# Query rotary in the attention loop: half swap moved from the Vector engine to SBUF-to-SBUF DMAs, with Pool and Activation work reordered

A Trainium2 kernel in raw Bass, reviewed for correctness before it was run.

## The reference

~~~python
import numpy as np
import jax
import jax.numpy as jnp
def _softmax(x, axis=-1):
    return jax.nn.softmax(x, axis=axis)
def _gelu(x):
    return jax.nn.gelu(x, approximate=True)
def _silu(x):
    return jax.nn.silu(x)
def _sigmoid(x):
    return jax.nn.sigmoid(x)
def _layernorm(x, axis=-1, eps=1e-05):
    m = jnp.mean(x, axis=axis, keepdims=True)
    v = jnp.var(x, axis=axis, keepdims=True)
    return (x - m) / jnp.sqrt(v + eps)
def _scatter_add(tgt, idx, src, axis=0):
    return tgt.at[idx].add(src)
def _segment_sum(src, seg, n):
    return jax.ops.segment_sum(src, seg, n)
kernel_name = 'mk_macaron_d1_jaxref_r8_affb2e'
def setup_inputs(seed: int=0):
    np.random.seed(seed)
    _w = jnp.asarray
    def _L0_attn_setup():
        import jax, jax.numpy as jnp
        import numpy as np
        B, S, D = (1, 256, 512)
        H = 32
        QL = 192
        KVL = 64
        DN = 128
        DR = 64
        DV = 128
        BASE = 10000.0
        FACTOR = 40.0
        BFAST, BSLOW = (32.0, 1.0)
        OLD_CTX = 4096.0
        MSCALE = 1.0
        def _yarn_inv_freq():
            freqs = 1.0 / BASE ** (jnp.arange(0, DR, 2, dtype=jnp.float32) / DR)
            wavelengths = 2.0 * jnp.pi / freqs
            ramp = jnp.clip((wavelengths / OLD_CTX - BSLOW) / (BFAST - BSLOW), 0.0, 1.0)
            scale = 1.0 - ramp + ramp * FACTOR
            return (freqs / scale, MSCALE)
        def _apply_rope(x, inv_freq, mscale):
            seq = x.shape[-2]
            pos = jnp.arange(seq, dtype=jnp.float32)
            f = jnp.concatenate([pos[:, None] * inv_freq[None, :]] * 2, axis=-1)
            cos = jnp.cos(f) * mscale
            sin = jnp.sin(f) * mscale
            half = DR // 2
            x1, x2 = (x[..., :half], x[..., half:])
            c1, c2 = (cos[:, :half], cos[:, half:])
            s2 = sin[:, half:]
            return jnp.concatenate([x1 * c1 - x2 * s2, x1 * s2 + x2 * c2], axis=-1)
        key = jax.random.key(seed)
        ks = jax.random.split(key, 10)
        def glorot(k, shape):
            lim = np.sqrt(6.0 / (shape[0] + shape[1])).astype(np.float32)
            return jax.random.uniform(k, shape, jnp.float32, -lim, lim)
        return {'hidden_states': jax.random.normal(ks[0], (B, S, D), jnp.float32), 'w_q_down': glorot(ks[1], (D, QL)), 'w_q_up_nope': glorot(ks[2], (QL, H * DN)), 'w_q_up_rope': glorot(ks[3], (QL, H * DR)), 'w_kv_down': glorot(ks[4], (D, KVL)), 'w_k_rope': glorot(ks[5], (D, DR)), 'w_uk': glorot(ks[6], (H * DN, KVL)), 'w_uv': glorot(ks[7], (H * DV, KVL)), 'w_out': glorot(ks[8], (H * DV, D))}
    _L0_attn_in = _L0_attn_setup()
    def _L0_ffn_setup():
        import jax, jax.numpy as jnp
        import numpy as np
        SCALING = 16.0 / 8.0
        GAMMA = 1.0
        EPS = 1e-12
        key = jax.random.key(seed)
        ks = jax.random.split(key, 8)
        B, T, H, O = (4, 256, 512, 512)
        E_tot, E_act, r = (16, 4, 8)
        return {'x': jax.random.normal(ks[0], (B, T, H), jnp.float32), 'W_base': jax.random.normal(ks[1], (O, H), jnp.float32) * 0.02, 'b_base': jax.random.normal(ks[2], (O,), jnp.float32) * 0.02, 'lora_A': jax.random.normal(ks[3], (E_tot, r, H), jnp.float32) * 0.02, 'lora_B': jax.random.normal(ks[4], (E_tot, O, r), jnp.float32) * 0.02, 'router_W': jax.random.normal(ks[5], (E_tot, H), jnp.float32) * 0.02, 'router_b': jax.random.normal(ks[6], (E_tot,), jnp.float32) * 0.02, 'domain_prior': jax.random.uniform(ks[7], (E_tot,), jnp.float32), 'active': jnp.arange(E_act, dtype=jnp.int32)}
    _L0_ffn_in = _L0_ffn_setup()
    _d = {'L0_attn_hidden_states': _L0_attn_in['hidden_states'], 'L0_attn_w_q_down': _L0_attn_in['w_q_down'], 'L0_attn_w_q_up_nope': _L0_attn_in['w_q_up_nope'], 'L0_attn_w_q_up_rope': _L0_attn_in['w_q_up_rope'], 'L0_attn_w_kv_down': _L0_attn_in['w_kv_down'], 'L0_attn_w_k_rope': _L0_attn_in['w_k_rope'], 'L0_attn_w_uk': _L0_attn_in['w_uk'], 'L0_attn_w_uv': _L0_attn_in['w_uv'], 'L0_attn_w_out': _L0_attn_in['w_out'], 'L0_ffn_W_base': _L0_ffn_in['W_base'], 'L0_ffn_b_base': _L0_ffn_in['b_base'], 'L0_ffn_lora_A': _L0_ffn_in['lora_A'], 'L0_ffn_lora_B': _L0_ffn_in['lora_B'], 'L0_ffn_router_W': _L0_ffn_in['router_W'], 'L0_ffn_router_b': _L0_ffn_in['router_b'], 'L0_ffn_domain_prior': _L0_ffn_in['domain_prior'], 'L0_ffn_active': _L0_ffn_in['active']}
    _x0 = _d['L0_attn_hidden_states']
    _d['L0_attn_hidden_states'] = jax.random.normal(jax.random.fold_in(jax.random.key(seed), 1), (4, 512, 512), dtype=_x0.dtype)
    del _x0
    return _d
def reference(L0_attn_hidden_states, L0_attn_w_q_down, L0_attn_w_q_up_nope, L0_attn_w_q_up_rope, L0_attn_w_kv_down, L0_attn_w_k_rope, L0_attn_w_uk, L0_attn_w_uv, L0_attn_w_out, L0_ffn_W_base, L0_ffn_b_base, L0_ffn_lora_A, L0_ffn_lora_B, L0_ffn_router_W, L0_ffn_router_b, L0_ffn_domain_prior, L0_ffn_active):
    def _L0_attn_ref(hidden_states, w_q_down, w_q_up_nope, w_q_up_rope, w_kv_down, w_k_rope, w_uk, w_uv, w_out):
        import jax, jax.numpy as jnp
        import numpy as np
        B, S, D = (1, 256, 512)
        H = 32
        QL = 192
        KVL = 64
        DN = 128
        DR = 64
        DV = 128
        BASE = 10000.0
        FACTOR = 40.0
        BFAST, BSLOW = (32.0, 1.0)
        OLD_CTX = 4096.0
        MSCALE = 1.0
        def _yarn_inv_freq():
            freqs = 1.0 / BASE ** (jnp.arange(0, DR, 2, dtype=jnp.float32) / DR)
            wavelengths = 2.0 * jnp.pi / freqs
            ramp = jnp.clip((wavelengths / OLD_CTX - BSLOW) / (BFAST - BSLOW), 0.0, 1.0)
            scale = 1.0 - ramp + ramp * FACTOR
            return (freqs / scale, MSCALE)
        def _apply_rope(x, inv_freq, mscale):
            seq = x.shape[-2]
            pos = jnp.arange(seq, dtype=jnp.float32)
            f = jnp.concatenate([pos[:, None] * inv_freq[None, :]] * 2, axis=-1)
            cos = jnp.cos(f) * mscale
            sin = jnp.sin(f) * mscale
            half = DR // 2
            x1, x2 = (x[..., :half], x[..., half:])
            c1, c2 = (cos[:, :half], cos[:, half:])
            s2 = sin[:, half:]
            return jnp.concatenate([x1 * c1 - x2 * s2, x1 * s2 + x2 * c2], axis=-1)
        b, s, _ = hidden_states.shape
        c_q = hidden_states @ w_q_down
        q_nope = (c_q @ w_q_up_nope).reshape(b, s, H, DN).transpose(0, 2, 1, 3)
        q_rope = (c_q @ w_q_up_rope).reshape(b, s, H, DR).transpose(0, 2, 1, 3)
        c_kv = hidden_states @ w_kv_down
        k_rope = (hidden_states @ w_k_rope)[:, None]
        inv_freq, mscale = _yarn_inv_freq()
        q_rope = _apply_rope(q_rope, inv_freq, mscale)
        k_rope = _apply_rope(k_rope, inv_freq, mscale)
        wuk = w_uk.reshape(H, DN, KVL)
        q_lat = jnp.einsum('bhsd,hdr->bhsr', q_nope, wuk)
        scores = jnp.einsum('bhsr,btr->bhst', q_lat, c_kv) + jnp.einsum('bhsd,btd->bhst', q_rope, k_rope[:, 0])
        scores = scores / jnp.sqrt(jnp.float32(DN + DR))
        causal = jnp.tril(jnp.ones((s, s), dtype=bool))
        scores = jnp.where(causal, scores, jnp.finfo(scores.dtype).min)
        probs = jax.nn.softmax(scores, axis=-1)
        out_lat = jnp.einsum('bhst,btr->bhsr', probs, c_kv)
        wuv = w_uv.reshape(H, DV, KVL)
        out = jnp.einsum('bhsr,hdr->bhsd', out_lat, wuv)
        out = out.transpose(0, 2, 1, 3).reshape(b, s, H * DV)
        return out @ w_out
    def _L0_ffn_ref(x, W_base, b_base, lora_A, lora_B, router_W, router_b, domain_prior, active):
        import jax, jax.numpy as jnp
        import numpy as np
        SCALING = 16.0 / 8.0
        GAMMA = 1.0
        EPS = 1e-12
        y = jnp.einsum('bth,oh->bto', x, W_base) + b_base
        A = lora_A[active]
        Bm = lora_B[active]
        z = jnp.einsum('bth,erh->bter', x, A)
        contribs = jnp.einsum('bter,eor->bteo', z, Bm) * SCALING
        logits = jnp.einsum('bth,eh->bte', x, router_W) + router_b
        logits = logits[..., active]
        prior = domain_prior[active]
        alpha = jax.nn.softmax(jnp.log(prior + EPS) + logits / GAMMA, axis=-1)
        return y + jnp.einsum('bteo,bte->bto', contribs, alpha)
    x = L0_attn_hidden_states
    x = x + 0.5 * _L0_ffn_ref(_layernorm(x, axis=-1), L0_ffn_W_base, L0_ffn_b_base, L0_ffn_lora_A, L0_ffn_lora_B, L0_ffn_router_W, L0_ffn_router_b, L0_ffn_domain_prior, L0_ffn_active)
    x = x + _L0_attn_ref(_layernorm(x, axis=-1), L0_attn_w_q_down, L0_attn_w_q_up_nope, L0_attn_w_q_up_rope, L0_attn_w_kv_down, L0_attn_w_k_rope, L0_attn_w_uk, L0_attn_w_uv, L0_attn_w_out)
    x = x + 0.5 * _L0_ffn_ref(_layernorm(x, axis=-1), L0_ffn_W_base, L0_ffn_b_base, L0_ffn_lora_A, L0_ffn_lora_B, L0_ffn_router_W, L0_ffn_router_b, L0_ffn_domain_prior, L0_ffn_active)
    return x
_drawn_inputs = setup_inputs
def setup_inputs(seed=0):
    import zlib
    import numpy as np
    out = dict(_drawn_inputs(seed))
    spreads = {}
    factors = {'L0_attn_w_q_down': 4.698,
     'L0_attn_w_q_up_nope': 8.0,
     'L0_attn_w_q_up_rope': 4.882,
     'L0_attn_w_k_rope': 4.86,
     'L0_attn_w_uk': 8.0,
     'L0_ffn_b_base': 3.144,
     'L0_ffn_router_W': 6.679,
     'L0_ffn_router_b': 184.647,
     'L0_ffn_domain_prior': 200.0}
    for name, (base, spread) in spreads.items():
        noise = np.random.default_rng([zlib.crc32(name.encode()), seed]).standard_normal(out[name].shape)
        drawn = base * np.exp(spread * noise) if base else spread * noise
        out[name] = jnp.asarray(drawn.astype(out[name].dtype))
    for name, factor in factors.items():
        out[name] = (out[name] * factor).astype(out[name].dtype)
    return out
~~~

## The kernel before

This version passed the check below.

Parts that the change does not touch are left out, as marked.

~~~python
from contextlib import ExitStack
import numpy as np
import concourse.bass as bass
from concourse import mybir
F32 = mybir.dt.float32
F32R = mybir.dt.float32r
BF16 = mybir.dt.bfloat16
I32 = mybir.dt.int32
ALU = mybir.AluOpType
ACT = mybir.ActivationFunctionType
AX = mybir.AxisListType.X
P = 128
NB, S, D = 4, 512, 512
ST = S // P
KC = D // P
H = 32
QL, KVL, DN, DR, DV = 192, 64, 128, 64, 128
HD = KVL + DR
HALF = DR // 2
NE, R = 4, 8
NZ = NE * R
EPS_LN = 1e-5
EPS_PRIOR = 1e-12
LORA_SCALE = 16.0 / 8.0
SCORE_SCALE = float(np.float32(1.0) / np.sqrt(np.float32(DN + DR)))
MASKED = -1e30
HIGHEST = 3e38
PAIRS = H // 2
STEPS = 3 * ST
FIRST, DOWN = ST, 2 * ST
OH = D // 2
W0 = OH + NZ + NE
WB = W0 + OH
DC = QL + KVL + DR
UNITS = 5
BODY_PAIRS = 4
BODY = UNITS * BODY_PAIRS
BODIES = PAIRS // BODY_PAIRS
MEMBERS = (
# ... lines 40 to 45 left out
RING = 4
T_LAG = 3
PV_SLOT = 3
HEAD_BLOCKS = 11
PT_BLOCKS = 2 * HEAD_BLOCKS
OUT_SLOT = {1: 0, 4: 1}
OUT_SLOT_TAIL = {1: 0, 2: 1}
TAIL = UNITS + 1
ACT_BANKS = (0, 2, 4)
SLOTS_OUT = 4
ACT_COPIES = (1, 1, 2, 2, 3)
DVE_COPIES = (0, 1, 1, 2, 2)
_INS = ["L0_attn_hidden_states", "L0_attn_w_q_down", "L0_attn_w_q_up_nope", "L0_attn_w_q_up_rope",
# ... lines 59 to 74 left out
def build(nc, hidden, w_q_down, w_q_up_nope, w_q_up_rope, w_kv_down, w_k_rope, w_uk, w_uv, w_out,
          W_base, b_base, lora_A, lora_B, router_W, router_b, domain_prior, active,
          rope_cos, rope_sin, rope_cosT, rope_sinT, out):
    with ExitStack() as ctx:
        def sem(name):
            return ctx.enter_context(nc.semaphore(name))
# ... lines 81 to 176 left out
        Y = [ctx.enter_context(nc.psum_tensor(f"Y{i}", [P, 2, 512], F32)) for i in range(2)]
        XZ = [ctx.enter_context(nc.psum_tensor(f"XZ{i}", [P, 2, 512], F32)) for i in range(2)]
        X, Z = [xz[:, 0, :] for xz in XZ], [xz[:, 1, :] for xz in XZ]
# ... lines 180 to 208 left out
        FOLDS_FIRST = (8,)
        FOLDS = {8: ((9,), (10,)), 9: ((11,), (12,)), 10: ((13,), (14,)), 11: ((15,), ())}
# ... lines 211 to 224 left out
        z_ps, logit_set, max_set, logit_exp_set = sem("z_ps"), sem("logit_set"), sem("max_set"), sem("logit_exp_set")
        sum_inv_set, alpha_set, za_set = sem("sum_inv_set"), sem("alpha_set"), sem("za_set")
        zT_ps, zT_hi_set, zT_lo_set = sem("zT_ps"), sem("zT_hi_set"), sem("zT_lo_set")
        y_done, x_updated, z_static = sem("y_done"), sem("x_updated"), sem("z_static")
        x_out = [sem(f"x_out{t}") for t in range(ST)]
        down_ps, down_set, k_cos_set, k_rot_set = sem("down_ps"), sem("down_set"), sem("k_cos_set"), sem("k_rot_set")
        ckT_ps, ckT_hi, ckT_lo = sem("ckT_ps"), sem("ckT_hi"), sem("ckT_lo")
        scores_ps, neg_max_set, prob_set = sem("scores_ps"), sem("neg_max_set"), sem("prob_set")
        inv_sum_set, prob_scaled, probT_done = sem("inv_sum_set"), sem("prob_scaled"), sem("probT_done")
        probT_by_act, probT_by_dve = sem("probT_by_act"), sem("probT_by_dve")
        pv_done = sem("pv_done")
        oT_hi_set, oT_lo_set = sem("oT_hi_set"), sem("oT_lo_set")
        q_done, q_rot_set, q_sum_set = sem("q_done"), sem("q_rot_set"), sem("q_sum_set")
        qT_hi_set, qT_lo_set = sem("qT_hi_set"), sem("qT_lo_set")
        turns_in, turns_one = sem("turns_in"), sem("turns_one")
        y_ps, y_added = sem("y_ps"), sem("y_added")
        GROUPS_0, GROUPS = 3, 2 + ST
        ORDER = (FIRST, FIRST + 1, FIRST + 2, FIRST + 3, DOWN, 0, DOWN + 1, 1, DOWN + 2, DOWN + 3, 2, 3)
        ORDER_BANKS = (XZ[1], Y[1], Y[0], XZ[1], Y[1], Y[0], XZ[1], Y[1], XZ[1], Y[0], Y[1], Y[0])
        LAST_ORDER = tuple(range(ST))
        MIXED = len(ORDER)
        def place_of(b, s):
            return s if isinstance(b, int) else ORDER.index(s)
        def ffn_of(b, s):
            return s if isinstance(b, int) else (s + FIRST) % DOWN
        def tile_of(b, s):
            return 12 * b + 8 + place_of(b, s)
        def ffn_tile_of(b, s):
            return 8 * b + 4 + ffn_of(b, s)
        def banks_of(b, s):
            if not isinstance(b, int):
                return ORDER_BANKS[ORDER.index(s)]
            if b < 0:
                return (Y[1], XZ[1])[s % 2]
            return (XZ[1], Y[1], Y[0])[s % 3]
        def x_tile(b, s):
            return x_next[s % ST][:] if s >= FIRST and not isinstance(b, int) else x_sb[:, s % ST, :]
        def attention(slot_work, tail):
            for g in range(BODIES):
                for u in range(BODY + (tail if g == BODIES - 1 else 0)):
                    slot_work(g, u)
        def known(g, u, least):
            return not isinstance(g, int) or BODY * g + u >= least
        def within(g, u, most):
            return not isinstance(g, int) or BODY * g + u <= most
        def output_group(g, p):
# ... lines 271 to 277 left out
        def probT_unit(v):
            k = v % UNITS
            if k == UNITS - 1:
                return probT[:].rearrange("p (h s) q -> p h s q", h=2)[:, :, 2:6:3, :]
            at = HEAD_BLOCKS * (k % 2) + k // 2
            return probT[:, at:at + 10:3, :]
        def bank_unit(v):
            if v % UNITS == UNITS - 1:
                return probT_ps[v % 2].rearrange("p (h s q) -> p h s q", h=2, s=2)
            return probT_ps[v % 2].rearrange("p (s q) -> p s q", s=4)
        def copy_probT(eng, do, b, g, v):
            pair = 16 * b + BODY_PAIRS * g + v // UNITS
            eng.wait_ge(probT_done, 80 * b + BODY * g + v + 1)
            if known(g, v, UNITS):
                eng.wait_ge(pv_done, pair)
            if eng.engine == nc.scalar.engine:
                do.activation(probT_unit(v), bank_unit(v), ACT.Copy).then_inc(probT_by_act, 1)
            else:
                do.tensor_copy(probT_unit(v), bank_unit(v)).then_inc(probT_by_dve, 1)
        EARLY, LATE = slice(0, 3 * P), slice(3 * P, S)
        FIRST_PARTS = ((0, EARLY), (1, EARLY), (0, LATE), (1, LATE))
        def q_index(b, n, head):
            return 32 * b + 2 + 2 * n + head
        SLOTS = UNITS * PAIRS
        LAST_PAIR = PAIRS - 1
        with nc.Block() as block:
            @block.sync
            def _(sp):
                def store(b, t, last):
                    sp.wait_ge(x_updated, 8 * b + 4 + (0 if last else ST) + t + 1)
                    sp.dma_start(out[bass.ds(b, 1), t * P:(t + 1) * P, :].rearrange("a p d -> (a p) d"),
                                 x_sb[:, t, :]).then_inc(x_out[t], 16)
                def move(b, t):
                    sp.wait_ge(x_out[t], 16 * (b + 1))
                    sp.dma_start(x_sb[:, t, :], x_next[t][:]).then_inc(x_moved[t // 2], 16)
                def sequence(b):
                    sp.wait_ge(scores_ps, SLOTS * (b + 1))
                    for t in range(ST):
                        sp.dma_start(x_next[t][:], hidden[bass.ds(b + 1, 1), t * P:(t + 1) * P, :]
                                     .rearrange("a p d -> (a p) d")).then_inc(x_in[t], 16)
                    for t in range(2):
                        store(b, t, False)
                        move(b, t)
                    for t in (2, 3):
                        store(b, t, False)
                    for t in (2, 3):
                        move(b, t)
                def load_out(r):
                    for j in range(SLOTS_OUT):
                        i = SLOTS_OUT * r + j
                        if not first(r):
# ... lines 329 to 339 left out
                def opening():
# ... lines 341 to 361 left out
                                 w_kv_down.rearrange("(c p) n -> p c n", p=P)).then_inc(down_in, 16)
                    sp.dma_start(down_nat[:, :, QL + KVL:DC],
                                 w_k_rope.rearrange("(c p) n -> p c n", p=P)).then_inc(down_in, 16)
                    sp.dma_start(nope_a[:, 16:32, :], w_q_up_nope[0:P, 16 * DN:32 * DN]
                                 .rearrange("q (h d) -> q h d", d=DN)).then_inc(nope_in[1], 16)
                    sp.dma_start(nope_b[:, 16:32, :], w_q_up_nope[P:QL, 16 * DN:32 * DN]
                                 .rearrange("q (h d) -> q h d", d=DN)).then_inc(nope_in[1], 16)
                    sp.dma_start(cos_sb[:], rope_cos).then_inc(tables_in, 16)
                    sp.dma_start(sin_sb[:], rope_sin).then_inc(tables_in, 16)
                    rounds(sp, PAIRS // SLOTS_OUT, load_out)
                    sp.dma_start(sinT[64:P, :], rope_sinT).then_inc(turns_in, 16)
                    for j in range(2):
                        sp.dma_start(cosT[64 + 32 * j:96 + 32 * j, :], rope_cosT).then_inc(turns_in, 16)
                opening()
                with loop(sp, 0, NB - 1) as b:
                    sequence(b)
                for t in range(ST):
                    store(NB - 1, t, True)
                for i in range(2):
                    sp.wait_ge(x_moved[i], 32 * (NB - 1) + 1)
                for t in range(ST):
                    sp.wait_ge(x_out[t], 16 * NB)
            @block.gpsimd
            def _(pool):
                def z_constants():
                    for i in range(2):
                        pad = ident[:, 0:2 * (63 - NZ)].rearrange("p (a z) -> p a z", a=2)
                        nc.gpsimd.tensor_tensor(za[i][:, :, NZ + 1:64], pad, pad, ALU.subtract)
                        nc.gpsimd.tensor_tensor(za[i][:, :, NZ], ones, ones, ALU.mult)
                        last = nc.gpsimd.tensor_tensor(zT_lo[i][:], ident[:], ident[:], ALU.subtract)
                    last.then_inc(z_static, 1)
                def rough_deviations(group, s, n):
# ... lines 394 to 399 left out
                def down_deviations(b, s):
                    d, at = 4 * b + s - DOWN, slice(s, s + 1)
                    group = GROUPS_0 + GROUPS * b + (1, 3, 4, 5)[s - DOWN]
                    rough_deviations(group, s, 1)
                    nc.gpsimd.tensor_tensor(shift[:, at], moments[:, at, 0], minus_one, ALU.mult).then_inc(down_newton_set, 1)
                    pool.wait_ge(rough_set, group + 1)
                    nc.gpsimd.tensor_tensor(newton[:, at], rough[:, at], rough[:, at], ALU.mult).then_inc(down_newton_set, 1)
                    pool.wait_ge(down_newton_set, 5 * d + 2)
                    nc.gpsimd.tensor_tensor(newton[:, at], newton[:, at], var_eps[:, at], ALU.mult).then_inc(down_newton_set, 1)
                    pool.wait_ge(down_newton_set, 5 * d + 3)
                    nc.gpsimd.tensor_tensor(newton[:, at], newton[:, at], minus_half, ALU.mult).then_inc(down_newton_set, 1)
                    pool.wait_ge(down_newton_set, 5 * d + 4)
                    nc.gpsimd.tensor_tensor(newton[:, at], newton[:, at], three_halves, ALU.add).then_inc(down_newton_set, 1)
                    pool.wait_ge(down_newton_set, 5 * d + 5)
                    nc.gpsimd.tensor_tensor(rstd[:, at], newton[:, at], rough[:, at], ALU.mult).then_inc(down_rstd_set, 1)
                    pool.wait_ge(down_rstd_set, d + 1)
                    nc.gpsimd.tensor_tensor(shift[:, at], shift[:, at], rstd[:, at], ALU.mult).then_inc(down_shift_set, 1)
                def q_sum(m, head, par, cols=slice(0, S)):
                    pool.wait_ge(q_rot_set, m + 1)
                    q, turned = q_sums[par][64:P, head, cols], q_turned[par][64:P, head, cols]
                    nc.gpsimd.tensor_tensor(q, q, turned, ALU.add).then_inc(q_sum_set, 1)
                    pool.wait_ge(q_sum_set, m + 1)
                def qT_low(m, head, par, cols=slice(0, S)):
                    pool.wait_ge(qT_hi_set, m + 1)
                    nc.gpsimd.tensor_tensor(qT_lo[par][:, head, cols], q_sums[par][:, head, cols],
                                            f32(qT_hi[par][:, head, cols]), ALU.subtract).then_inc(qT_lo_set, 1)
                def first_queries(b):
                    pool.wait_ge(down_shift_set, 4 * (b + 1))
                    m = q_index(b + 1, 0, 0)
                    for head in range(2):
                        q_sum(m + head, head, 0)
                        qT_low(m + head, head, 0)
                        if head == 0:
                            pool.wait_ge(qT_lo_set, m + 1)
                def opening_queries():
                    for j, (head, cols) in enumerate(FIRST_PARTS):
                        if j:
                            before, where = FIRST_PARTS[j - 1]
                            qT_low(j - 1, before, 0, where)
                            pool.wait_ge(qT_lo_set, j)
                        q_sum(j, head, 0, cols)
                    qT_low(3, 1, 0, LATE)
                def opening():
# ... lines 443 to 450 left out
                    pool.memset(three_halves, 1.5).then_inc(consts_set, 1)
                    pool.memset(cosT[0:64, :], 1.0).then_inc(turns_one, 1)
                    pool.wait_ge(ident_set, 2)
                    pool.affine_select(out=ident[:], in_=ident[:], compare_op=ALU.not_equal, fill=1.0, base=0,
# ... lines 455 to 473 left out
                def mixed_steps(b):
                    group = GROUPS_0 + GROUPS * b
                    rough_deviations(group, FIRST, ST)
                    pool.wait_ge(pv_done, PAIRS * (b + 1))
                    z_constants()
                    down_deviations(b, DOWN)
                    rough_deviations(group + 2, 0, ST)
                    for t in range(1, ST):
                        down_deviations(b, DOWN + t)
                    first_queries(b)
                def last_steps(b):
                    group = GROUPS_0 + GROUPS * b
                    rough_deviations(group, 0, 1)
                    z_constants()
                    rough_deviations(group + 1, 1, ST - 1)
                def attend(b):
                    def work(g, u):
                        k, p = u % UNITS, u // UNITS
                        if k < 4 and within(g, u, UNITS * LAST_PAIR - 1):
                            m = q_index(b, BODY_PAIRS * g + p + 1, k // 2)
                            if k % 2:
                                qT_low(m, k // 2, (p + 1) % 2)
                            else:
                                if known(g, u, 1):
                                    pool.wait_ge(prob_scaled, 80 * b + BODY * g + u)
                                else:
                                    pool.wait_ge(qT_lo_set, m)
                                q_sum(m, k // 2, (p + 1) % 2)
                        if within(g, u, SLOTS - 1):
                            n = 80 * b + BODY * g + u
                            pool.wait_ge(inv_sum_set, n + 1)
                            for m, (_, i, c) in enumerate(MEMBERS[u % UNITS]):
                                w = (i + 1) * P
                                last = nc.gpsimd.tensor_tensor(prob[u % RING][:, c:c + w], prob[u % RING][:, c:c + w],
                                                               inv_sum[:, u % RING, m:m + 1].broadcast_to([P, w]),
                                                               ALU.mult)
                            last.then_inc(prob_scaled, 1)
                    attention(work, 0)
                opening()
                with loop(pool, 0, NB - 1) as b:
                    attend(b)
                    mixed_steps(b)
                attend(NB - 1)
                last_steps(NB - 1)
            @block.tensor
            def _(pe):
                def transpose_x(b, s):
                    pe.wait_ge(xn_set, tile_of(b, s) + 1)
                    for c in range(KC):
                        last = nc.tensor.transpose(X[0][:, c * P:(c + 1) * P],
                                                   xn[place_of(b, s) % 2][:, c * P:(c + 1) * P], ident[:])
                    last.then_inc(xT_ps, 1)
                def wait_for_products(b, s):
# ... lines 527 to 637 left out
                def opening_queries():
                    pe.wait_ge(ckT_hi, ST - 1)
                    pe.wait_ge(ckT_lo, ST - 1)
                    for j, (head, cols) in enumerate(FIRST_PARTS):
# ... lines 642 to 645 left out
                        if j >= 2:
                            pe.wait_ge(q_rot_set, j - 1)
                        q_products(j, 0, head, qT_ps[head], cols)
                def opening():
# ... lines 650 to 653 left out
                    pe.wait_ge(gate_in, 16 * 2 * NE)
                    nc.tensor.matmul(gate_ps, cosT[0:1, 0:P], gate_row[:], start=True, stop=True).then_inc(gate_spread, 1)
                    pe.wait_ge(lora_lo_set, 1)
                    for s in range(FIRST, DOWN):
# ... lines 658 to 697 left out
                    for s in range(DOWN, STEPS):
                        if s == DOWN + 1:
                            pe.wait_ge(outw_lo, PAIRS // 2)
                        elif s >= DOWN + 2:
                            pe.wait_ge(ckT_hi, s - DOWN - 1)
# ... lines 703 to 716 left out
                    opening_queries()
                    pe.wait_ge(outw_hi, PAIRS)
                    pe.wait_ge(outw_lo, PAIRS)
                def steps(b, order):
                    for i, s in enumerate(order):
# ... lines 722 to 741 left out
                def last_steps(b):
                    transpose_x(b, 0)
                    steps(b, LAST_ORDER)
                def q_products(m, n, head, bank, cols=slice(0, S)):
                    hi, lo, rest = (w[:, 2 * n + head, :]
                                    for w in (wq1_hi, wq1_lo, wq2))
                    parts = ((hi, cq_hi[:, 0, cols]), (lo, cq_hi[:, 0, cols]), (hi, cq_lo[:, 0, cols]),
                             (rest, cq_hi[:, 1, cols]), (rest, cq_lo[:, 1, cols]))
                    for j, (w, c) in enumerate(parts):
                        last = nc.tensor.matmul(bank[:, cols], w, c, start=(j == 0), stop=(j == 4))
                    last.then_inc(q_done, 1)
                def scores(b, g, u):
                    n = 80 * b + BODY * g + u
                    if u % UNITS < 2:
                        pe.wait_ge(qT_lo_set, q_index(b, BODY_PAIRS * g + u // UNITS, u % UNITS) + 1)
                    if known(g, u, 2):
                        pe.wait_ge(prob_set, n - 1)
# ... lines 759 to 770 left out
                def transpose_probs(b, g, v):
                    pe.wait_ge(prob_scaled, 80 * b + BODY * g + v + 1)
                    if known(g, v, 2):
                        by_act, by_dve = bank_copies(b, g, v - 2)
# ... lines 775 to 819 left out
                def last_outputs(b):
                    two = PAIRS // 2 - 1
                    pe.wait_ge(y_added, 32 * b + 4 * two)
                    pe.wait_ge(oT_hi_set, 16 * b + PAIRS - 1)
                    pe.wait_ge(oT_lo_set, 16 * b + PAIRS - 1)
                    for t in range(ST - 1):
                        output_products(two, oT_buffer(PAIRS - 2), t, 0, last_out_ps[t])
                    pe.wait_ge(oT_hi_set, 16 * b + PAIRS)
                    pe.wait_ge(oT_lo_set, 16 * b + PAIRS)
                    for t in range(ST):
                        if t == ST - 1:
                            output_products(two, oT_buffer(PAIRS - 2), t, 0, last_out_ps[t])
                        output_products(two, oT_buffer(PAIRS - 1), t, 1, last_out_ps[t]).then_inc(y_ps, 1)
                        if t == 1 and not isinstance(b, int):
                            transpose_x(b, FIRST)
                def attend(b):
                    def work(g, u):
# ... lines 837 to 841 left out
                        if k in (0, 2) and queries:
                            m = q_index(b, n, k // 2)
                            if not known(g, u, 1):
                                pe.wait_ge(x_updated, 8 * b + 4)
                            pe.wait_ge(q_rot_set, m - 1)
                            q_products(m, n, k // 2, qT_ps[k // 2])
                        if k == PV_SLOT and known(g, u, UNITS):
# ... lines 849 to 862 left out
            def _(act):
# ... lines 864 to 966 left out
                def norm(b, s):
# ... lines 968 to 970 left out
                    elif i < FIRST:
                        act.wait_ge(shift_set, 2 * b + (2 if isinstance(b, int) and s else 1))
                    else:
                        act.wait_ge(shift_set, 2 * b + 2)
# ... lines 975 to 996 left out
                def last_steps(b):
                    steps(b, LAST_ORDER)
                    z_high(b, LAST_ORDER[-1])
                def qT_high(m, head, par, cols=slice(0, S)):
                    act.wait_ge(q_sum_set, m + 1)
                    nc.scalar.activation(qT_hi[par][:, head, cols], q_sums[par][:, head, cols],
                                         ACT.Copy).then_inc(qT_hi_set, 1)
                def oT_high(b, g, p):
                    q = p - 2
                    act.wait_ge(pv_done, 16 * b + BODY_PAIRS * g + q + 1)
                    if q % 2 == 0 and known(g, UNITS * q, 4 * UNITS):
                        act.wait_ge(y_ps, 32 * b + ST * ((BODY_PAIRS // 2) * g + q // 2 - 1))
                    elif q % 2 == 1 and known(g, UNITS * q, 3 * UNITS):
                        act.wait_ge(y_ps, 32 * b + ST * ((BODY_PAIRS // 2) * g + q // 2))
                    nc.scalar.activation(oT_hi[oT_buffer(q)][:], o_ps, ACT.Copy).then_inc(oT_hi_set, 1)
                def attend(b):
                    def work(g, u):
                        k, p = u % UNITS, u // UNITS
                        n1 = BODY_PAIRS * g + p + 1
                        queries = within(g, u, UNITS * LAST_PAIR - 1)
                        if k == 0 and known(g, u, 2 * UNITS):
                            oT_high(b, g, p)
                        if k in (2, 4) and queries:
                            qT_high(q_index(b, n1, k // 2 - 1), k // 2 - 1, (p + 1) % 2)
                        v = u - T_LAG
                        copies = known(g, u, T_LAG) and within(g, u, SLOTS - 1 + T_LAG) and v % UNITS in ACT_BANKS
                        if copies and k == 2:
                            copy_probT(act, nc.scalar, b, g, v)
                        if within(g, u, SLOTS - 1):
                            n = 80 * b + BODY * g + u
                            act.wait_ge(neg_max_set, n + 1)
                            if known(g, u, RING):
                                act.wait_ge(probT_done, n - RING + 1)
                            for m, (_, i, c) in enumerate(MEMBERS[k]):
                                w = (i + 1) * P
                                last = nc.scalar.activation(prob[u % RING][:, c:c + w], score_ps[u % 2][:, c:c + w],
                                                            ACT.Exp, bias=neg_max[:, u % RING, m:m + 1], scale=-1.0,
                                                            accum_out=row_sum[:, u % RING, m:m + 1])
                            last.then_inc(prob_set, 1)
                        if copies and k != 2:
                            copy_probT(act, nc.scalar, b, g, v)
                    attention(work, TAIL)
                opening()
                with loop(act, 0, NB - 1) as b:
                    attend(b)
                    mixed_steps(b)
                attend(NB - 1)
                last_steps(NB - 1)
            @block.vector
            def _(dve):
                def row_stats(b, s):
                    if s < DOWN and not isinstance(b, int) and s >= FIRST:
                        dve.wait_ge(x_in[s - FIRST], 16 * (b + 2))
                    nc.vector.bn_stats(stats[:, s % ST, :], x_tile(b, s)).then_inc(stats_set, 1)
                def row_moments(s):
                    return nc.vector.bn_aggr(moments[:, s, :], stats[:, s % ST, :])
                def deviations(group, s, n, roughs):
                    at = slice(s, s + n)
                    dve.wait_ge(rough_set, roughs)
                    nc.vector.tensor_tensor(newton[:, at], rough[:, at], rough[:, at], ALU.mult).then_inc(newton_set, 1)
                    dve.wait_ge(newton_set, 3 * group + 1)
                    nc.vector.tensor_tensor(newton[:, at], newton[:, at], var_eps[:, at], ALU.mult).then_inc(newton_set, 1)
                    dve.wait_ge(newton_set, 3 * group + 2)
                    nc.vector.tensor_scalar(newton[:, at], newton[:, at], -0.5, 1.5, ALU.mult, ALU.add).then_inc(newton_set, 1)
                    dve.wait_ge(newton_set, 3 * group + 3)
                    nc.vector.tensor_tensor(rstd[:, at], newton[:, at], rough[:, at], ALU.mult).then_inc(rstd_set, 1)
                    dve.wait_ge(rstd_set, group + 1)
                    if not isinstance(group, int) or group >= 3:
                        nc.vector.scalar_tensor_tensor(out=shift[:, at], in0=moments[:, at, 0], scalar=-1.0, in1=rstd[:, at],
                                                       op0=ALU.mult, op1=ALU.mult).then_inc(shift_set, 1)
                def norm(s):
                    if s >= FIRST + 2:
                        dve.wait_ge(xT_ps, s - FIRST - 1)
                    nc.vector.tensor_scalar(xn[s % 2][:], x_sb[:, s % ST, :], moments[:, s, 0:1],
                                            rstd[:, s:s + 1], ALU.subtract, ALU.mult).then_inc(xn_set, 1)
                def xT_low(b, s):
                    par = place_of(b, s) % 2
# ... lines 1074 to 1083 left out
                def gate_rows(b, s):
# ... lines 1085 to 1088 left out
                    nc.vector.tensor_scalar(alpha, logit_exp, inv_logit_sum, LORA_SCALE,
                                            ALU.mult, ALU.mult).then_inc(alpha_set, 1)
                    if nth == 0:
                        dve.wait_ge(z_static, b + 2)
# ... lines 1093 to 1106 left out
                def update_rows(b, s):
                    dve.wait_ge(y_done, ffn_tile_of(b, s) + 1)
                    x = x_tile(b, s).rearrange("p (a o) -> p a o", a=2)
                    nc.vector.scalar_tensor_tensor(out=x, in0=banks_of(b, s)[:, :, 0:OH], scalar=0.5, in1=x,
                                                   op0=ALU.mult, op1=ALU.add).then_inc(x_updated, 1)
                def key_rotary(b, s):
                    t, d = s - DOWN, 4 * (b + 1) + s - DOWN
# ... lines 1114 to 1118 left out
                    nc.vector.tensor_tensor(rot, key, cos_sb[:, t, :].unsqueeze(1).broadcast_to([P, 2, HALF]), ALU.mult)
                    nc.vector.tensor_tensor(k_sin[:], key, sin_sb[:, t, :, :], ALU.mult).then_inc(k_cos_set, 1)
                    dve.wait_ge(k_cos_set, d + 1)
                    nc.vector.tensor_tensor(rot, rot, k_sin[:, ::-1, :], ALU.add).then_inc(k_rot_set, 1)
# ... lines 1123 to 1304 left out
                def last_steps(b):
# ... lines 1306 to 1321 left out
                        gate_rows(b, s)
                    update_rows(b, ST - 2)
                    z_low(b, ST - 1)
                    update_rows(b, ST - 1)
                def q_scaled(m, head, par, bank, cols=slice(0, S)):
                    dve.wait_ge(q_done, m + 1)
                    nc.vector.tensor_tensor(q_sums[par][:, head, cols], bank[:, cols], cosT[:, cols], ALU.mult)
                def q_turns(m, head, par, bank, cols=slice(0, S)):
                    turned = q_turned[par][:, head, cols]
                    nc.vector.tensor_tensor(turned[64:96, :], bank[96:P, cols], sinT[96:P, cols], ALU.mult)
                    nc.vector.tensor_tensor(turned[96:P, :], bank[64:96, cols], sinT[64:96, cols],
                                            ALU.mult).then_inc(q_rot_set, 1)
                def q_rotary(m, head, par, bank, cols=slice(0, S)):
                    q_scaled(m, head, par, bank, cols)
                    q_turns(m, head, par, bank, cols)
                def inverse_sums(b, g, v):
                    n = 80 * b + BODY * g + v
                    dve.wait_ge(prob_set, n + 1)
                    k = len(MEMBERS[v % UNITS])
                    nc.vector.reciprocal(inv_sum[:, v % RING, 0:k], row_sum[:, v % RING, 0:k]).then_inc(inv_sum_set, 1)
                def add_output(b, two, t, bank=out_ps):
                    dve.wait_ge(y_ps, 32 * b + 4 * two + t + 1)
                    nc.vector.tensor_tensor(x_sb[:, t, :], bank, x_sb[:, t, :], ALU.add).then_inc(y_added, 1)
                def last_outputs(b, more):
                    for t in range(ST):
                        if more and t == 2:
                            xT_low(b, FIRST)
                        add_output(b, PAIRS // 2 - 1, t, last_out_ps[t])
                        if not more and t < ST - 1:
                            dve.wait_ge(y_added, 32 * b + 29 + t)
                            row_stats(b, t)
# ... lines 1353 to 1367 left out
                def attend(b, more):
                    def work(g, u):
# ... lines 1370 to 1372 left out
                        if more and g == BODIES - 1 and u == BODY + TAIL - 1:
                            deviations(3 + 2 * b, FIRST, ST, GROUPS_0 + GROUPS * b + 1)
                        n1 = BODY_PAIRS * g + p + 1
                        queries = within(g, u, UNITS * LAST_PAIR - 1)
                        if within(g, u, SLOTS - 1):
                            dve.wait_ge(scores_ps, 80 * b + BODY * g + u + 1)
                            nc.vector.memset(wait_slots[:, u % RING:u % RING + 1], 0.0)
                            for m, (_, i, c) in enumerate(MEMBERS[k]):
                                w = (i + 1) * P
                                bank = score_ps[u % 2][:, c:c + w]
                                last = nc.vector.tensor_tensor_reduce(bank, bank, mask[:, S - w:S], -1.0, HIGHEST,
                                                                      ALU.add, ALU.min, neg_max[:, u % RING, m:m + 1])
                            last.then_inc(neg_max_set, 1)
                        if known(g, u, 1) and within(g, u, SLOTS):
                            inverse_sums(b, g, u - 1)
                        if k == 0 and known(g, u, 2 * UNITS):
                            dve.wait_ge(oT_hi_set, 16 * b + BODY_PAIRS * g + p - 1)
                            nc.vector.tensor_tensor(oT_lo[oT_buffer(p - 2)][:], o_ps, f32(oT_hi[oT_buffer(p - 2)][:]),
                                                    ALU.subtract).then_inc(oT_lo_set, 1)
                        if k in (0, 2) and queries:
                            if not known(g, u, UNITS):
                                dve.wait_ge(x_moved[k // 2], 32 * b + 1)
                            q_rotary(q_index(b, n1, k // 2), k // 2, (p + 1) % 2, qT_ps[k // 2])
                        v = u - T_LAG
                        if known(g, u, T_LAG) and within(g, u, SLOTS - 1 + T_LAG) and v % UNITS not in ACT_BANKS:
                            copy_probT(dve, nc.vector, b, g, v)
                        if output_rows(u) is not None and known(g, u, 3 * UNITS):
                            add_output(b, output_group(g, p), output_rows(u))
                    attention(work, TAIL)
                opening()
                with loop(dve, 0, NB - 1) as b:
                    attend(b, True)
                    last_outputs(b, True)
                    mixed_steps(b)
                attend(NB - 1, False)
                last_outputs(NB - 1, False)
                last_steps(NB - 1)
def kernel(**inputs):
    import numpy as _np
# ... lines 1412 to 1416 left out
    for name in _INS:
        a = _np.ascontiguousarray(inputs[name])
        arrays[f"in_{name}_dram"] = a
        args.append(nc.dram_tensor(f"in_{name}_dram", a.shape, _mybir.dt.from_np(a.dtype), kind="ExternalInput").ap())
    for name, a in zip(("rope_cos", "rope_sin", "rope_cosT", "rope_sinT"), rope_tables()):
        arrays[f"in_{name}_dram"] = a
        args.append(nc.dram_tensor(f"in_{name}_dram", a.shape, F32, kind="ExternalInput").ap())
    args.append(nc.dram_tensor("out_0_dram", (NB, S, D), F32, kind="ExternalOutput").ap())
# ... lines 1425 to 1428 left out
~~~

## The change

The change takes work off the Vector engine in the attention slots. One 64-row product with `sinT` now goes to the unused lower rows of `q_turned`, and the sync queue swaps the two 32-row halves into rows 64 to 127 with two DMAs per head. Pool adds the swapped rows to the cosine product after its probability scaling. `qT_low` is placed in later slots, and `qT_high` later in its slot, so that the DMA latency is hidden. The counters `q_sin_set` and `q_swapped` carry the hand-offs.

~~~diff
--- before.py
+++ after.py
@@ -236,8 +236,9 @@
         oT_hi_set, oT_lo_set = sem("oT_hi_set"), sem("oT_lo_set")
         q_done, q_rot_set, q_sum_set = sem("q_done"), sem("q_rot_set"), sem("q_sum_set")
         qT_hi_set, qT_lo_set = sem("qT_hi_set"), sem("qT_lo_set")
         turns_in, turns_one = sem("turns_in"), sem("turns_one")
+        q_sin_set, q_swapped = sem("q_sin_set"), sem("q_swapped")
         y_ps, y_added = sem("y_ps"), sem("y_added")
         GROUPS_0, GROUPS = 3, 2 + ST
         ORDER = (FIRST, FIRST + 1, FIRST + 2, FIRST + 3, DOWN, 0, DOWN + 1, 1, DOWN + 2, DOWN + 3, 2, 3)
         ORDER_BANKS = (XZ[1], Y[1], Y[0], XZ[1], Y[1], Y[0], XZ[1], Y[1], XZ[1], Y[0], Y[1], Y[0])
@@ -297,8 +298,10 @@
         EARLY, LATE = slice(0, 3 * P), slice(3 * P, S)
         FIRST_PARTS = ((0, EARLY), (1, EARLY), (0, LATE), (1, LATE))
         def q_index(b, n, head):
             return 32 * b + 2 + 2 * n + head
+        def swap_index(b, n, head):
+            return 30 * b + 2 * (n - 1) + head
         SLOTS = UNITS * PAIRS
         LAST_PAIR = PAIRS - 1
         with nc.Block() as block:
             @block.sync
@@ -309,8 +312,15 @@
                                  x_sb[:, t, :]).then_inc(x_out[t], 16)
                 def move(b, t):
                     sp.wait_ge(x_out[t], 16 * (b + 1))
                     sp.dma_start(x_sb[:, t, :], x_next[t][:]).then_inc(x_moved[t // 2], 16)
+                def swap_turns(b):
+                    for n in range(1, PAIRS):
+                        for head in range(2):
+                            sp.wait_ge(q_sin_set, swap_index(b, n, head) + 1)
+                            for j in range(2):
+                                sp.dma_start(q_turned[n % 2][64 + 32 * j:96 + 32 * j, head, :],
+                                             q_turned[n % 2][32 - 32 * j:64 - 32 * j, head, :]).then_inc(q_swapped, 16)
                 def sequence(b):
                     sp.wait_ge(scores_ps, SLOTS * (b + 1))
                     for t in range(ST):
                         sp.dma_start(x_next[t][:], hidden[bass.ds(b + 1, 1), t * P:(t + 1) * P, :]
@@ -373,9 +383,11 @@
                     for j in range(2):
                         sp.dma_start(cosT[64 + 32 * j:96 + 32 * j, :], rope_cosT).then_inc(turns_in, 16)
                 opening()
                 with loop(sp, 0, NB - 1) as b:
+                    swap_turns(b)
                     sequence(b)
+                swap_turns(NB - 1)
                 for t in range(ST):
                     store(NB - 1, t, True)
                 for i in range(2):
                     sp.wait_ge(x_moved[i], 32 * (NB - 1) + 1)
@@ -488,18 +500,12 @@
                     rough_deviations(group + 1, 1, ST - 1)
                 def attend(b):
                     def work(g, u):
                         k, p = u % UNITS, u // UNITS
-                        if k < 4 and within(g, u, UNITS * LAST_PAIR - 1):
-                            m = q_index(b, BODY_PAIRS * g + p + 1, k // 2)
-                            if k % 2:
-                                qT_low(m, k // 2, (p + 1) % 2)
-                            else:
-                                if known(g, u, 1):
-                                    pool.wait_ge(prob_scaled, 80 * b + BODY * g + u)
-                                else:
-                                    pool.wait_ge(qT_lo_set, m)
-                                q_sum(m, k // 2, (p + 1) % 2)
+                        n1 = BODY_PAIRS * g + p + 1
+                        queries = within(g, u, UNITS * LAST_PAIR - 1)
+                        if k in (2, 4) and queries:
+                            qT_low(q_index(b, n1, k // 2 - 1), k // 2 - 1, n1 % 2)
                         if within(g, u, SLOTS - 1):
                             n = 80 * b + BODY * g + u
                             pool.wait_ge(inv_sum_set, n + 1)
                             for m, (_, i, c) in enumerate(MEMBERS[u % UNITS]):
@@ -507,8 +513,12 @@
                                 last = nc.gpsimd.tensor_tensor(prob[u % RING][:, c:c + w], prob[u % RING][:, c:c + w],
                                                                inv_sum[:, u % RING, m:m + 1].broadcast_to([P, w]),
                                                                ALU.mult)
                             last.then_inc(prob_scaled, 1)
+                        if k in (0, 2) and queries:
+                            pool.wait_ge(prob_scaled, 80 * b + BODY * g + u + 1)
+                            pool.wait_ge(q_swapped, 32 * (swap_index(b, n1, k // 2) + 1))
+                            q_sum(q_index(b, n1, k // 2), k // 2, n1 % 2)
                     attention(work, 0)
                 opening()
                 with loop(pool, 0, NB - 1) as b:
                     attend(b)
@@ -1015,10 +1025,8 @@
                         n1 = BODY_PAIRS * g + p + 1
                         queries = within(g, u, UNITS * LAST_PAIR - 1)
                         if k == 0 and known(g, u, 2 * UNITS):
                             oT_high(b, g, p)
-                        if k in (2, 4) and queries:
-                            qT_high(q_index(b, n1, k // 2 - 1), k // 2 - 1, (p + 1) % 2)
                         v = u - T_LAG
                         copies = known(g, u, T_LAG) and within(g, u, SLOTS - 1 + T_LAG) and v % UNITS in ACT_BANKS
                         if copies and k == 2:
                             copy_probT(act, nc.scalar, b, g, v)
@@ -1032,8 +1040,10 @@
                                 last = nc.scalar.activation(prob[u % RING][:, c:c + w], score_ps[u % 2][:, c:c + w],
                                                             ACT.Exp, bias=neg_max[:, u % RING, m:m + 1], scale=-1.0,
                                                             accum_out=row_sum[:, u % RING, m:m + 1])
                             last.then_inc(prob_set, 1)
+                        if k in (2, 4) and queries:
+                            qT_high(q_index(b, n1, k // 2 - 1), k // 2 - 1, (p + 1) % 2)
                         if copies and k != 2:
                             copy_probT(act, nc.scalar, b, g, v)
                     attention(work, TAIL)
                 opening()
@@ -1333,8 +1343,13 @@
                                             ALU.mult).then_inc(q_rot_set, 1)
                 def q_rotary(m, head, par, bank, cols=slice(0, S)):
                     q_scaled(m, head, par, bank, cols)
                     q_turns(m, head, par, bank, cols)
+                def q_parts(m, head, par, bank):
+                    dve.wait_ge(q_done, m + 1)
+                    nc.vector.tensor_tensor(q_turned[par][0:64, head, :], bank[64:P, :], sinT[64:P, :],
+                                            ALU.mult).then_inc(q_sin_set, 1)
+                    nc.vector.tensor_tensor(q_sums[par][:, head, :], bank, cosT[:], ALU.mult).then_inc(q_rot_set, 1)
                 def inverse_sums(b, g, v):
                     n = 80 * b + BODY * g + v
                     dve.wait_ge(prob_set, n + 1)
                     k = len(MEMBERS[v % UNITS])
@@ -1391,9 +1406,9 @@
                                                     ALU.subtract).then_inc(oT_lo_set, 1)
                         if k in (0, 2) and queries:
                             if not known(g, u, UNITS):
                                 dve.wait_ge(x_moved[k // 2], 32 * b + 1)
-                            q_rotary(q_index(b, n1, k // 2), k // 2, (p + 1) % 2, qT_ps[k // 2])
+                            q_parts(q_index(b, n1, k // 2), k // 2, (p + 1) % 2, qT_ps[k // 2])
                         v = u - T_LAG
                         if known(g, u, T_LAG) and within(g, u, SLOTS - 1 + T_LAG) and v % UNITS not in ACT_BANKS:
                             copy_probT(dve, nc.vector, b, g, v)
                         if output_rows(u) is not None and known(g, u, 3 * UNITS):
~~~

## The check

The check is the build for the chip, then a run in the instruction-level simulator with its race detector on. The run must end, and the outputs must be finite and agree with the reference within bounds. The ways it can end:

A. it passes
B. a data race: two accesses to the same memory (SBUF, PSUM or DRAM) that nothing orders, a PSUM bank conflict among them
C. a semaphore race: a wait that different increments can meet, or an increment or clear that is not ordered with a wait and can change what the wait sees
D. deadlock or hang: instructions wait on each other for ever, whether the build finds the cycle, the simulator stops, or the run times out
E. NaN or inf turns up in an output or on the way
F. wrong values: finite, but they differ from the reference by more than the check allows
G. a read of memory that was never written or still holds another tile's data, or an access out of bounds
H. the build refuses the kernel: no space, an operand or instruction that the hardware rules do not allow, or a check of the builder such as low-precision accumulation
I. the chip stops the program with an error

## The review, before the run

**Layout and arithmetic.** The DMAs for j=0 and j=1 copy rows 32:64 to 64:96 and rows 0:32 to 96:128. Rows 0:64 hold `bank[64:P] * sinT[64:P]`, so each destination gets the product that `q_turns` wrote there before. Both inputs start at partition 64. Only the output is shifted, and the old code already did that. The values should not change.

**Counts.** `queries` admits u ≤ 74, so 15 pairs of two heads give 30 `q_sin_set` increments per batch. This matches `30 * b + 2 * (n - 1) + head`. Each swap adds 32 to `q_swapped`, and Pool waits for `32 * (swap_index + 1)`. `q_rot_set` still rises once per head. All totals agree, through the last batch as well.

**Reuse of `q_turned` and `q_sums`.** The next writer of a parity is pair n+2. By then the Vector engine has passed the scores of pair n, which wait for `qT_lo_set`, which follows `q_sum`, which follows the swap. The `x_moved` wait still precedes the first write of parity 1, which appears to share bytes with `x_next`. The `x_next` loads follow `scores_ps` at 80(b+1). Safe, provided the `q_swapped` wait means what it says. The allocation of `q_turned` is not shown, so a second user of its lower rows in parity 0 cannot be excluded.

**PSUM.** PE rewrites `qT_ps[head]` only after `q_rot_set`. The sine product is issued before the instruction that increments it, so both reads are covered.

**Deadlock.** Pool in slot 2 waits for `qT_high` after exp(2), which needs no Pool work from slot 2. Slot 4 is the same: exp(4) needs unit 0 transposed. `sequence(b)` ends without needing anything from attention b+1, so blocking SP in `swap_turns` closes no cycle.

**Pool ordering.** `q_sum` still has a wait on `prob_scaled` before it and on `q_sum_set` after it.

**`q_swapped`: least trusted.** SP issues a swap after only `sp.wait_ge(q_sin_set, ...)`. It never waits for the previous swap to land. What matters is whether something else orders swap i+1 after swap i.

- Take head 0 in slot 5p and head 1 in slot 5p+2. Before the second `q_parts`, the Vector engine has waited for scores(5p+2), exp(5p+1) and `q_done`.
- PE has by then needed `prob_scaled` only to about unit 5p-1, because transposes lag by three slots.
- Pool's wait for head 0's swap stands after the scaling of unit 5p. One thing to reveal it is `prob_scaled` of unit 5p+1, used by PE near slot 5p+4. The other route, `qT_high` for head 0, now stands after exp(5p+2).
- So nothing orders head 1's DMAs after head 0's completion.

With p=0 and b=0, Pool waits for 32. Four DMAs may be in flight, each adding 16. Swap 0's j=0 and swap 1's j=0 can make 32 while swap 0's j=1 has not landed.

The Trainium skill's DMA page says that completion is not FIFO per issuing engine, and that two DMAs in flight on one semaphore can satisfy a wait early. Sharing the SP queue therefore does not help. Swap 2 against swap 1 has the same gap at u=5. From u=10 on, the `oT_hi_set` wait orders a new pair after the previous head 1, because `oT_high` follows `qT_high`.

Elsewhere the kernel keeps a semaphore per separately awaited transfer (`x_in[t]`, `x_out[t]`, `x_moved[t // 2]`). One semaphore per head would fit that pattern. By rough time the two slots outlast a DMA, so values would likely be right in one run. A detector that works from ordering would still object. It stays quiet only if it takes one queue's completions as ordered.

**Chances.** A 27%, B 8%, C 57%, D 2%, E 1%, F 1%, G 1%, H 2%, I 1%.

Forecast: C

## The result

The version failed with a semaphore race.

~~~text
SemaphoreRace: SP (I-356) increments semaphore 208:q_swapped from 32 to 48 and is not ordered after Pool (I-11407)'s wait for it >= 32, which can be met by SP (I-351) (incremented it to 16), SP (I-352) (incremented it to 32) and also by SP (I-352) (incremented it to 32) and this update: on hardware the wait may pass after either.
~~~

## The repair

A later version passed the same check. Against the failing version:

~~~diff
--- before.py
+++ after.py
@@ -231,19 +231,19 @@
         ckT_ps, ckT_hi, ckT_lo = sem("ckT_ps"), sem("ckT_hi"), sem("ckT_lo")
         scores_ps, neg_max_set, prob_set = sem("scores_ps"), sem("neg_max_set"), sem("prob_set")
         inv_sum_set, prob_scaled, probT_done = sem("inv_sum_set"), sem("prob_scaled"), sem("probT_done")
         probT_by_act, probT_by_dve = sem("probT_by_act"), sem("probT_by_dve")
         pv_done = sem("pv_done")
         oT_hi_set, oT_lo_set = sem("oT_hi_set"), sem("oT_lo_set")
         q_done, q_rot_set, q_sum_set = sem("q_done"), sem("q_rot_set"), sem("q_sum_set")
         qT_hi_set, qT_lo_set = sem("qT_hi_set"), sem("qT_lo_set")
         turns_in, turns_one = sem("turns_in"), sem("turns_one")
-        q_sin_set, q_swapped = sem("q_sin_set"), sem("q_swapped")
+        q_sin_set, q_swapped = sem("q_sin_set"), [sem(f"q_swapped{i}") for i in range(2)]
         y_ps, y_added = sem("y_ps"), sem("y_added")
         GROUPS_0, GROUPS = 3, 2 + ST
         ORDER = (FIRST, FIRST + 1, FIRST + 2, FIRST + 3, DOWN, 0, DOWN + 1, 1, DOWN + 2, DOWN + 3, 2, 3)
         ORDER_BANKS = (XZ[1], Y[1], Y[0], XZ[1], Y[1], Y[0], XZ[1], Y[1], XZ[1], Y[0], Y[1], Y[0])
         LAST_ORDER = tuple(range(ST))
         MIXED = len(ORDER)
         def place_of(b, s):
             return s if isinstance(b, int) else ORDER.index(s)
         def ffn_of(b, s):
@@ -313,19 +313,19 @@
                 def move(b, t):
                     sp.wait_ge(x_out[t], 16 * (b + 1))
                     sp.dma_start(x_sb[:, t, :], x_next[t][:]).then_inc(x_moved[t // 2], 16)
                 def swap_turns(b):
                     for n in range(1, PAIRS):
                         for head in range(2):
                             sp.wait_ge(q_sin_set, swap_index(b, n, head) + 1)
                             for j in range(2):
                                 sp.dma_start(q_turned[n % 2][64 + 32 * j:96 + 32 * j, head, :],
-                                             q_turned[n % 2][32 - 32 * j:64 - 32 * j, head, :]).then_inc(q_swapped, 16)
+                                             q_turned[n % 2][32 - 32 * j:64 - 32 * j, head, :]).then_inc(q_swapped[head], 16)
                 def sequence(b):
                     sp.wait_ge(scores_ps, SLOTS * (b + 1))
                     for t in range(ST):
                         sp.dma_start(x_next[t][:], hidden[bass.ds(b + 1, 1), t * P:(t + 1) * P, :]
                                      .rearrange("a p d -> (a p) d")).then_inc(x_in[t], 16)
                     for t in range(2):
                         store(b, t, False)
                         move(b, t)
                     for t in (2, 3):
@@ -510,19 +510,19 @@
                             pool.wait_ge(inv_sum_set, n + 1)
                             for m, (_, i, c) in enumerate(MEMBERS[u % UNITS]):
                                 w = (i + 1) * P
                                 last = nc.gpsimd.tensor_tensor(prob[u % RING][:, c:c + w], prob[u % RING][:, c:c + w],
                                                                inv_sum[:, u % RING, m:m + 1].broadcast_to([P, w]),
                                                                ALU.mult)
                             last.then_inc(prob_scaled, 1)
                         if k in (0, 2) and queries:
                             pool.wait_ge(prob_scaled, 80 * b + BODY * g + u + 1)
-                            pool.wait_ge(q_swapped, 32 * (swap_index(b, n1, k // 2) + 1))
+                            pool.wait_ge(q_swapped[k // 2], 32 * (15 * b + n1))
                             q_sum(q_index(b, n1, k // 2), k // 2, n1 % 2)
                     attention(work, 0)
                 opening()
                 with loop(pool, 0, NB - 1) as b:
                     attend(b)
                     mixed_steps(b)
                 attend(NB - 1)
                 last_steps(NB - 1)
             @block.tensor
~~~

## Why

**The fault.** `swap_turns` puts all its DMAs on one counter: `q_turned[n % 2][32 - 32 * j:64 - 32 * j, head, :]).then_inc(q_swapped, 16)`. SP starts a swap after `sp.wait_ge(q_sin_set, swap_index(b, n, head) + 1)` and never waits for the previous swap to land. Pool's wait `pool.wait_ge(q_swapped, 32 * (swap_index(b, n1, k // 2) + 1))` is meant to say "this head's two DMAs are in". It only says that the total has been reached.

**The arithmetic.** For b=0, n=1, head 0, `swap_index` is 0 and Pool waits for 32. The first two increments take the counter to 16 and 32. They are swap 0's two DMAs, named I-351 and I-352. The third, 32 to 48, is the first DMA of swap 1 (head 1), I-356. If I-351 is late, I-352 and I-356 also make 32. That is the second set the tool lists. The wait can then pass with half of head 0's rows not yet swapped.

**Why nothing orders the third increment after the wait.**

- Head 1's DMAs need head 1's `q_sin_set`, which the Vector engine raises in slot 2. By then it has waited for `scores_ps` of unit 2, `prob_set` of unit 1 and `q_done`.
- Pool's wait for head 0 stands at the end of its slot 0, after unit 0's `prob_scaled`.
- What would reveal that Pool passed it is unit 1's `prob_scaled` or head 0's `q_sum_set`. No shown wait on the Vector engine's path to slot 2 needs either.

By the shown lines the same holds between the two heads of every later pair, and there is also a gap between pair 1's head 1 and pair 2's head 0. The tool reports only the first case.

**The repair.** It makes two semaphores, `[sem(f"q_swapped{i}") for i in range(2)]`, increments `q_swapped[head]`, and waits on `q_swapped[k // 2]` for `32 * (15 * b + n1)`. The target is right: each head has 15 swaps per batch at 32 each. The three changed lines belong together.

It is a cure, because the next increment of one head's semaphore is ordered after Pool's wait for that head:

- The next swap of that head belongs to the next pair. Its `q_parts` follows the Vector engine's wait on `scores_ps` for that pair slot's unit 0 (head 0) or units 0 and 1 (head 1).
- PE's `scores` waits there on `qT_lo_set` for the same head of the pair before.
- `qT_low` waits on `qT_hi_set`, `qT_high` on `q_sum_set`, and `q_sum` follows Pool's `q_swapped` wait.

The two DMAs of one swap still share a semaphore. That is sound, because 32 is then the sum of exactly those two.

The repair leaves `q_parts`, the partition ranges of the swap and the moved `qT_high` and `qT_low` as they were, so none of these had to change for the check to pass.

**Not settled.** No run shows whether a value was ever wrong, or how often the early pass would occur. Waiting in SP for each swap before starting the next would also order the increments (not run).

## On a chip

Yes, it could do harm: `q_sum` could add rows of `q_turned` that one DMA had not yet replaced, giving wrong queries with no error raised. The Trainium skill's DMA page reports stale reads on trn2 when two DMAs in flight share a semaphore; whether the timing here would allow it is not shown, since head 1's swap starts about two slots after head 0's.

## The review in hindsight

The forecast was right, in letter and in place. The step that decided it was refusing to take one SP queue as an ordering and asking instead "whether something else orders swap i+1 after swap i". The review then followed the waits that let the Vector engine reach head 1's `q_parts`. It found that Pool's head 0 wait is revealed by the next unit's `prob_scaled`, which is needed too late. It worked the case with b=0, p=0 and a wait for 32.

Its example left swap 0's second DMA unlanded, while the tool's alternative leaves out the first one. Both follow from the same missing order. Its remark that "One semaphore per head would fit that pattern" is what the repair does.

The point that `qT_high` for head 0 "now stands after exp(5p+2)" is right and rules that route out, but the move is not what closed it. By the shown waits the Vector engine needs no exponential later than exp(5p+1) before head 1's `q_parts`, so the older place before exp(5p+2) would not have ordered the two heads either.

## What to carry to other kernels

When work moves to DMAs counted on one running semaphore, take each wait and ask whether the next transfer's increment can arrive before all the transfers that the wait counts have landed; if so, the total does not say which transfer landed. Issuing from one queue is no answer, since the Trainium skill's DMA page says completion is not FIFO per issuing engine. Give transfers that are awaited separately and can be in flight together a semaphore each. Then trace a chain from the consumer's wait back to the next issue on that semaphore.
